# A change to a kernel

A Trainium2 kernel in raw Bass. Each change is traced through the code before it is run; then its result is given, and at the end why.

## The inputs

From the reference program:

~~~python
kernel_name = 'mk_xattn_ffn_d2_seqx_r4_72fc23'
~~~

The reference program's inputs, by name, type and shape:

~~~text
x: float32 [4, 512, 256]
ctx_1024: float32 [4, 512, 256]
L0_xattn_Wq: float32 [256, 256]
L0_xattn_bq: float32 [256]
L0_xattn_Wk: float32 [256, 256]
L0_xattn_bk: float32 [256]
L0_xattn_Wv: float32 [256, 256]
L0_xattn_bv: float32 [256]
L0_xattn_Wo: float32 [256, 256]
L0_xattn_bo: float32 [256]
L0_ffn_W_up: float32 [1024, 256]
L0_ffn_W_down: float32 [256, 1024]
L0_ffn_W_q: float32 [512, 256]
L0_ffn_keys: float32 [4, 64, 2, 64]
L0_ffn_down_embed: float32 [1024, 256]
L0_ffn_up_embed: float32 [1024, 256]
L1_xattn_Wq: float32 [256, 256]
L1_xattn_Wk: float32 [256, 256]
L1_xattn_Wv: float32 [256, 256]
L1_ffn_ln_gamma: float32 [256]
L1_ffn_ln_beta: float32 [256]
L1_ffn_gate_w: float32 [8, 256]
L1_ffn_w1: float32 [8, 512, 256]
L1_ffn_w2: float32 [8, 256, 512]
~~~

## The kernel

This version passes the check below. Parts that the changes do not touch are left out, as marked.

~~~python
from collections import Counter, namedtuple
from contextlib import ExitStack
import numpy as np
import concourse.bass as bass
from concourse import mybir
ALU = mybir.AluOpType
ACT = mybir.ActivationFunctionType
AX = mybir.AxisListType.X
F32 = mybir.dt.float32
F32R = mybir.dt.float32r
F16 = mybir.dt.float16
U32 = mybir.dt.uint32
P = 128
B, T, D = 4, 512, 256
# ... lines 15 to 18 left out
NU = NG * TT
# ... lines 20 to 27 left out
LASTU = B * NU
# ... lines 29 to 37 left out
NE = 1024
EC = NE // P
RH, NK, RD = 4, 64, 64
# ... lines 41 to 43 left out
NTL = B * TT
# ... lines 45 to 50 left out
NTOK = B * T
CAP = NTOK
NTILE = (2 * NTOK - ME) // P + ME
XROWS = ME * CAP + NTILE * P
# ... lines 55 to 82 left out
        at, n = TAB[name]
# ... lines 84 to 105 left out
FINISH = {**whole({20: ("on", 0), 21: ("on", 1)}), **halves(23, "wo")}
FINISH_2 = {**whole({20: ("on", 0), 21: ("on", 1)}), **halves(22, "wo")}
FINISH_LAST = whole({21: ("on", 0), 22: ("on", 1), 23: ("wo", 0), 24: ("wo", 1)})
# ... lines 109 to 117 left out
BUSY = {LASTU + 5: 2, LASTU + 13: 3}
STEPS = (range(-HG, LASTU + 9), range(-HG, LASTU + 18))
# ... lines 120 to 123 left out
def attention_jobs():
    n, count, table, at, turn, last = 0, {"a": 0, "d": 0}, [], {}, Counter(), {}
# ... lines 126 to 133 left out
    for L in range(2):
        steps = {}
        def add(U, kind, b, i, half=None):
# ... lines 137 to 143 left out
            elif L == 0 and U > LASTU:
# ... lines 145 to 160 left out
        def add_keys(U, half):
            banks = next_pair() if L or U < LATE else (2 + 2 * half, 3 + 2 * half)
            done = 2 * (LASTU * L + U) + half + 1
# ... lines 164 to 169 left out
        for kind, i in FIRST if L == 0 else ():
            add("first", kind, 0, i)
        for U in STEPS[L]:
# ... lines 173 to 184 left out
            scores = [("s", n // (4 * NU), n % (4 * NU), None) for n in range(scored, min(scored + more, 4 * LASTU), 2)]
            scored += more
            if 0 <= U < LASTU:
# ... lines 188 to 190 left out
            if 0 <= U < LASTU:
# ... lines 192 to 194 left out
            if U >= 6 and U % 4 == 2 and U - 6 < LASTU:
# ... lines 196 to 204 left out
            if U % 4 == 1 and 1 < U < LASTU - 3:
# ... lines 206 to 208 left out
def front_order():
    order = []
    for s in range(NTL + 3):
        if 0 <= s - 3 < NTL:
            order += [("at", s - 3, 0), ("at", s - 3, 1)]
        if s + 2 < NTL:
            order.append(("sim", s + 2, 0))
# ... lines 216 to 232 left out
class Own:
    def __init__(self, eng, sem):
        self.eng, self.sem, self.k = eng, sem, 0
    def __call__(self, ins):
        ins.then_inc(self.sem, 1)
        self.k += 1
    def wait(self):
        self.eng.wait_ge(self.sem, self.k)
def build(nc, a, out):
    ctx = ExitStack()
    with ctx:
        sb = lambda name, shape, dt=F32: ctx.enter_context(nc.sbuf_tensor(name, shape, dt))
        sem = lambda name: ctx.enter_context(nc.semaphore(name))
        rows = nc.dram_tensor("qk_rows", (2, B, 4, 3, P, T), F32, kind="Internal").ap()
        xg = nc.dram_tensor("expert_rows", (XROWS, XW), F32, kind="Internal").ap()
        yg = nc.dram_tensor("expert_out", (2 * NTOK, D), F32, kind="Internal").ap()
        wx = nc.dram_tensor("expert_weights_split", (ME, P, EW), F32, kind="Internal").ap()
        w_first = sb("w_first", [P, 4, KC, D])
        wo = w_first[:, 3]
        wq, wk, wv = [[w_first[:, i], sb(f"w{name}1", [P, KC, D])] for i, name in enumerate("qkv")]
# ... lines 253 to 292 left out
        eb = lambda name, shape, dt=F32: early.enter_context(nc.sbuf_tensor(name, shape, dt))
# ... lines 294 to 298 left out
        ctxT = eb("ctxT", [P, 2, KC, T])
        xnT = eb("xnT", [P, KC, T])
# ... lines 301 to 307 left out
        wdown_e = eb("wdown_e", [P, KC, NE])
# ... lines 309 to 365 left out
        simcat = [xnT[:, i, :] for i in range(2)]
# ... lines 367 to 371 left out
        wide = ([pt[:, 2 * i:2 * i + 2, :].rearrange("p a t -> p (a t)") for i in range(4)]
                + [moe_w[:, i // 2, (i % 2) * NE:(i % 2 + 1) * NE] for i in range(4)]
                + [w_first[:, 2 * i:2 * i + 2].rearrange("p a k d -> p (a k d)") for i in range(2)] + [wff1[:, 0]])
        weight = lambda n, h: wide[sum(KEEP[:h]) + n % KEEP[h]]
        s64 = one_row[:, 1, :].bitcast(F32).rearrange("p (r h i j) -> p r h i j", r=2, h=RH, i=8)
        e64 = wdown_e[:, 1, 0:768].rearrange("p (r h i j) -> p r h i j", r=RING, h=RH, i=8)
        accT = xn[:].rearrange("p t d -> p (t d)")
        ffh = [on[:].rearrange("p t d -> p (t d)"), wff1[:, 1]]
        half_of = lambda buf, i: buf[:, 4 * i:4 * i + 4, :].rearrange("p a t -> p (a t)")
        ff1s = [half_of(sq, i).rearrange("p (k n) -> p k n", k=KC) for i in range(2)]
        downs = [half_of(sk, i).rearrange("p (k n) -> p k n", k=KC) for i in range(2)]
        wst_hl = [wst[:, i].rearrange("p (w i n) -> p w i n", w=2, i=2) for i in range(2)]
        raw = [moe_w[:, i].rearrange("p (w n) -> p w n", w=2) for i in range(2)]
        col = lambda name: tab[:, TAB[name][0]:sum(TAB[name])]
        st_rows = pt[:, 0:2, :]
        st_dist = pt[:, 3, 0:P]
# ... lines 388 to 398 left out
        table, at, jobs, emptied, keys = attention_jobs()
        front = {item: n for n, item in enumerate(front_order())}
# ... lines 401 to 404 left out
        s_x = [sem(f"x_in{b}") for b in range(B)]
        s_ctx = [sem(f"ctx_in{i}") for i in range(2)]
        s_wk = sem("key_weights_in"); s_wqk = sem("query_weights_in"); s_w = sem("weights_in"); s_late = sem("late_weights_in"); s_ci = sem("consts_in")
        s_selin = sem("selector_in"); s_sel = sem("selector_ready")
        s_conv = sem("consts_ready"); s_ms = sem("memsets_done"); s_fps = sem("first_pairs_psum"); s_fpl = sem("first_pairs_high"); s_fp = sem("first_pairs_stacked"); s_fb = sem("first_pairs_bias_in"); s_wf = sem("first_weights_arranged")
        s_wrl = sem("wret_split"); s_gi = sem("gate_weights_scaled"); s_wr = sem("ret_weights_in"); s_dk = sem("first_key_rows_written"); s_rows_in = sem("row_patterns_in"); s_crow = sem("const_rows_ready"); s_crowp = sem("const_rows_ready_later"); s_one = sem("one_row_ready"); s_rowin = sem("one_rows_in")
        s_bo_bc = sem("bo_ready"); s_va0 = sem("v_pads_ready")
        s_lnv = sem("ln_var"); s_lnd = sem("ln_sd"); s_rstd = sem("ln_rstd"); s_ln = sem("ln_out"); s_ln0 = sem("ln_out_first")
        s_job = sem("job_psum"); s_jd = sem("job_emptied_dve"); s_ja = sem("job_emptied_act")
        s_hi = sem("qk_high"); s_dw = sem("rows_written"); s_ld = [sem(f"stack_in{g}") for g in range(NG)]
        s_mr = [sem(f"max_rows_in{i}") for i in range(2)]
        s_st = sem("scoresT_psum"); s_e = sem("probs_ready")
        s_pv = sem("pv_psum"); s_near = sem("near_bias_applied"); s_nr = sem("near_bias_ready"); s_oT = sem("o_copied"); s_xb = sem("x_plus_bo"); s_res = sem("residual_added")
        s_n1 = sem("ln1_out"); s_wh = sem("weights_hi"); s_wl = sem("down_weights_split"); s_wl2 = sem("up_weights_split")
        s_front = sem("front_psum"); s_fe = sem("front_emptied"); s_xsl = sem("x_split")
        s_top = sem("top8_ready"); s_small = sem("top8_exp"); s_rz = sem("top8_sum"); s_cl = sem("clamped_pairs"); s_wc = sem("clamped_weight")
        s_tl = sem("sim_lo")
        s_S = sem("logit_psum"); s_pe = sem("p_exp"); s_pm = sem("p_masked")
        s_hd = sem("hd_psum"); s_u = sem("u_ready"); s_w4 = sem("expert_weights"); s_sum = sem("heads_added"); s_pown = sem("pool_own")
        s_f = sem("ff_psum"); s_fs = sem("ff_silu"); s_pre = sem("first_rows_low"); s_fd = sem("ff_down"); s_yu = sem("y_up"); s_x2 = sem("x2_ready")
        s_bh = sem("first_tiles_high"); s_v1 = sem("ln1_seed"); s_r1 = sem("ln1_rstd"); s_cn = sem("first_norm_out"); s_v2 = sem("ln2_seed"); s_r2 = sem("ln2_rstd")
        s_zero = sem("expert_rows_zeroed"); s_tab = sem("tables_in");
        s_raw = [sem(f"raw_weights_in{i}") for i in range(2)]
        s_wsp = sem("expert_weights_split"); s_wxo = [sem(f"expert_weights_out{i}") for i in range(2)]; s_wx = [sem(f"expert_in{e}") for e in range(ME)]
        s_seed = sem("ln3_seed"); s_rs3 = sem("ln3_rstd"); s_ln3 = sem("ln3_out")
        s_gm = sem("gate_shifted"); s_ge = sem("gate_exp"); s_pick = sem("experts_picked"); s_nb = sem("last_norm_bias")
        s_row = sem("sim_rows_ready"); s_rows = sem("expert_rows_known"); s_sent = [sem(f"rows_sent{i}") for i in range(2)]
        s_tile = sem("tile_tables"); s_xr = [sem(f"tile_in{i}") for i in range(3)]
        s_t1 = sem("tile_turned"); s_xh = sem("tile_hi"); s_xl = sem("tile_split")
        s_up = sem("up_psum"); s_gelu = sem("gelu_ready"); s_t2 = sem("gelu_turned")
        s_gh = sem("gelu_hi"); s_gl = sem("gelu_split"); s_dn = sem("down_psum")
        s_meta = sem("tile_rows_out"); s_y = sem("y_scaled"); s_yo = [sem(f"y_sent{i}") for i in range(3)]
        s_yin = [sem(f"y_in{i}") for i in range(4)]; s_fin = sem("out_ready")
        s_o = sem("out_stored")
        s_own = sem("dve_own")
# ... lines 440 to 444 left out
        tokens_of = lambda job: slice(0, T) if job.half is None else slice(T // 2 * job.half, T // 2 * (job.half + 1))
        tokens = lambda v: v.rearrange("(t p) d -> p t d", p=P)
        block = ctx.enter_context(nc.Block())
        @block.sync
        def _(sp):
            def load_ctx(L, b):
                if L == 0 and b >= 2:
                    sp.wait_ge(s_job, at[0, "v", b - 2, 1].n + 1)
                if L == 1 and b < 2:
                    sp.wait_ge(s_job, at[0, "v", b + 2, 1].n + 1)
                if L == 1 and b == 2:
                    sp.wait_ge(s_front, front["v", 0, 1] + 1)
                if L == 1 and b == 3:
                    sp.wait_ge(s_job, at[1, "v", 1, 1].n + 1)
                sp.dma_start(ctxT[:, b % 2], kcut(a["ctx"][b])).then_inc(s_ctx[b % 2], 16)
            def write_rows(L, b, kind, s):
                j = 2 * (kind == "k") + s
                if L and b == 0:
# ... lines 463 to 470 left out
            def load_stacks(L, b, g):
                if b:
                    sp.wait_ge(s_st, 2 * (LASTU * L + NU * (b - 1) + 4 * g + 3) + 2)
# ... lines 474 to 506 left out
            def attention(L):
                for U in STEPS[L]:
                    for b in range(B):
# ... lines 510 to 518 left out
                        if b + 2 < B and u == NEXT_CTX[L][b]:
                            load_ctx(L, b + 2)
            sp.dma_start(x_tok[:, 0], tokens(a["x"][0])).then_inc(s_x[0], 16)
            load_ctx(0, 0)
# ... lines 523 to 531 left out
            load_ctx(0, 1)
# ... lines 533 to 545 left out
            load_max(0, 0, 0)
            sp.wait_ge(s_crowp, 4)
            for g in range(2, NG):
                for s in range(2):
                    stack(0, 0, g, s, sk)
                    stack(0, 0, g, s, sq)
            sp.dma_start(st_sel, a["c_sel"]).then_inc(s_selin, 16)
            attention(0)
            load_ctx(1, 0)
            load_ctx(1, 1)
            xg_rows = xg.rearrange("(p k) w -> p k w", p=P)
            for i in range(4):
                n = XROWS // P
                k0, k1 = n * i // 4, n * (i + 1) // 4
                sp.dma_start(xg_rows[:, k0:k1, :], zero[:].unsqueeze(1).broadcast_to([P, k1 - k0, XW])).then_inc(s_zero, 16)
            first_rows()
            attention(1)
            sp.wait_ge(s_st, 4 * LASTU)
            sp.wait_ge(s_pv, 2 * LASTU)
            def last_expert(e, parts):
                n = EW // 4
                at_e = (ME - 1 - e) * EW
                for i in parts:
                    sp.dma_start(wexp[:, at_e + i * n:at_e + (i + 1) * n].bitcast(F32), wx[e, :, i * n:(i + 1) * n]).then_inc(s_wx[e], 16)
# ... lines 570 to 584 left out
            for i in range(3):
                sp.wait_ge(s_yo[i], 16 * len(range(i, NTILE, 3)))
            for b in range(B):
                for i in range(2):
                    sp.dma_start(yfin[:, b, i], tokens(yg[NTOK * i + T * b:NTOK * i + T * (b + 1), :])).then_inc(s_yin[b], 16)
# ... lines 590 to 594 left out
        def _(pool):
# ... lines 596 to 601 left out
            for dst, src in (
                (bo_bc[:], a["bo"].rearrange("(a n) -> a n", a=1).broadcast_to([P, D])), (bvc[:], a["bv"]),
                (gw[:, :, 0:ME], kcut(a["gate"])), (gcol[:, 0:KC], a["gamma"]),
                (gcol[:, KC:2 * KC], a["beta"]), (wo[:], kcut(a["wo0"])),
# ... lines 606 to 618 left out
            def wret_low(k):
                pool.wait_ge(s_ja, at[0, "wr", 0, k].done)
                pool.tensor_tensor(wret[:, 1, k, :], wret_full[:, k, :], wret[:, 0, k, :].bitcast(F32), ALU.subtract).then_inc(s_wrl, 1)
            def bias_out():
                pool.wait_ge(s_ja, at[0, "gb", 0, 0].done)
                pool.tensor_tensor(bo_bc[:], bo_full, bo_bc[:], ALU.add).then_inc(s_bo_bc, 1)
            def norm(L, b, blocks=range(TT)):
# ... lines 626 to 629 left out
                else:
                    pool.wait_ge(s_job, at[L, "xt", b - 1, 1].n + 1)
                for t in blocks:
                    pool.tensor_scalar(xn[:, t, :], x_tok[:, b, t, :], mv[:, b, t, 0:1], rstd[:, b, t:t + 1],
                                       ALU.subtract, ALU.mult).then_inc(s_ln, 1)
# ... lines 635 to 670 left out
            def split_low(e, i2):
                i = e % 2
                pool.wait_ge(s_wsp, 3 * e + 1)
                pool.tensor_tensor(wst_hl[i][:, i2, 1], raw[i][:, i2], wst_hl[i][:, i2, 0].bitcast(F32), ALU.subtract).then_inc(s_wsp, 1)
# ... lines 675 to 689 left out
            def late_weights(i):
                dst, src = (
                    (wdown_e[:], kcut(a["down_e"])), (wff1[:], kcut(a["ff1"])), (wup_e[:], kcut(a["up_e"])), (wff2[:], kcut(a["ff2"])),
                    (last_up[:], a["up_e"][NE - 1:NE, :].broadcast_to([P, D])),
                    (wk[1][:], kcut(a["wk1"])), (wv[1][:], kcut(a["wv1"])), (wq[1][:], kcut(a["wq1"])),
# ... lines 695 to 700 left out
            for U in range(LASTU):
# ... lines 702 to 733 left out
            def rstd1_newton(n):
# ... lines 735 to 737 left out
                for i in range(NEWTON):
                    own(pool.tensor_tensor(half, dst, dst, ALU.mult))
                    own.wait()
                    own(pool.tensor_tensor(half, half, var, ALU.mult))
                    own.wait()
                    own(pool.tensor_scalar(half, half, -0.5, 1.5, ALU.mult, ALU.add))
                    own.wait()
                    own(pool.tensor_tensor(dst, dst, half, ALU.mult))
                    own.wait()
                pool.sem_inc(s_r1, 1)
            rstd1_newton(0)
            pool.wait_ge(s_wl, 1)
            pool.wait_ge(s_wh, 2)
            pool.tensor_tensor(ff1s[1], wff1[:], ff1s[0].bitcast(F32), ALU.subtract).then_inc(s_wl2, 1)
            def clamped_pairs(n):
                r = n % RING
                pool.wait_ge(s_rz, n + 1)
                if n >= RING:
# ... lines 756 to 780 left out
            pool.wait_ge(s_wl, 1)
# ... lines 782 to 809 left out
            def norm3(b):
# ... lines 811 to 813 left out
                for t in range(TT):
                    pool.tensor_scalar(pay[:, b % 2, t, 0:D], x_tok[:, b, t, :], mv3[:, t, 0:1], rs3[:, 0, t:t + 1],
                                       ALU.subtract, ALU.mult).then_inc(s_ln3, 1)
            def send_rows(b, blocks):
# ... lines 818 to 820 left out
                for t in blocks:
                    for s in range(2):
                        pool.indirect_dma_start(xg, bass.IndirectOffsetOnAxis(ap=rowi[:, b, s, t:t + 1], axis=0), pay[:, b % 2, t, :], None,
                                                bounds_check=XROWS - 1, oob_is_err=False).then_inc(s_sent[b % 2], 16)
            norm(1, 1)
            for U in STEPS[1]:
                if U >= 6 and U % 4 == 2 and U - 6 < LASTU - 4:
# ... lines 828 to 848 left out
                if U in range(41, 57, 2):
                    if U == 41:
                        pool.wait_ge(s_job, at[1, "v", B - 1, 1].n + 1)
                        pool.wait_ge(s_dw, rows_out(2 * B))
                    load_expert(2 + (U - 41) // 8, (U - 41) // 2 % 4)
            for j in range(NTILE):
                if j == 0:
                    pool.wait_ge(s_tile, 1)
                pool.wait_ge(s_meta, j + 1)
                pool.wait_ge(s_y, j + 1)
                pool.indirect_dma_start(yg, bass.IndirectOffsetOnAxis(ap=dest[:, j:j + 1], axis=0), yo[:, j % 3, :], None,
                                        bounds_check=2 * NTOK - 1, oob_is_err=False).then_inc(s_yo[j % 3], 16)
        @block.scalar
        def _(act):
            for dst, src in ((wk[0][:], kcut(a["wk0"])), (bqk[:, 1, :], a["bk"])):
                act.dma_start(dst, src).then_inc(s_wk, 16)
            for dst, src in ((wq[0][:], kcut(a["wq0"])), (bqk[:, 0, :], a["bq"]), (wv[0][:], kcut(a["wv0"]))):
                act.dma_start(dst, src).then_inc(s_wqk, 16)
            def empty(L, job):
                act.wait_ge(s_job, job.n + 1)
                src = ps[:, job.bank, :]
                if job.kind == "xt":
                    act.copy(xnT[:, job.i, :], src).then_inc(s_ja, 1)
                if job.kind == "on":
                    if L == 0 and job.b == B - 1 and job.i == 0:
                        act.wait_ge(s_top, 2)
                    act.copy(xnT[:, job.i, :], src).then_inc(s_ja, 1)
                if job.kind == "nx":
                    if job.i == 0:
                        act.wait_ge(s_dw, rows_out(B))
                    act.copy(xst[job.i][:, 0].rearrange("p k t -> p (k t)"), src).then_inc(s_bh, 1)
                if job.kind == "nt":
                    act.copy(turned[job.i][:, 0], src).then_inc(s_bh, 1)
                if job.kind == "gt":
                    act.copy(xnT3[:, job.i, :], src).then_inc(s_ja, 1)
                if job.kind == "wr":
                    act.copy(wret[:, 0, job.i, :], src)
                    act.copy(wret_full[:, job.i, :], src).then_inc(s_ja, 1)
                if job.kind == "gb":
                    act.copy(bo_full, src[:, 0:D])
                    act.copy(gbc[:], src[:, D:D + 2 * ME].rearrange("p (i e) -> p i e", i=2)).then_inc(s_ja, 1)
                if job.kind == "v":
# ... lines 891 to 895 left out
                    ins.then_inc(s_ja, 1)
# ... lines 897 to 911 left out
            def attention(L):
# ... lines 913 to 921 left out
                for U in STEPS[L]:
                    Ug = LASTU * L + U
# ... lines 924 to 928 left out
                    if L == 0 and U == LASTU:
                        act.wait_ge(s_late, 16 * 8)
                        act.wait_ge(s_wxo[1], 16 * ME // 2)
                        act.copy(downs[0], wdown_e[:]).then_inc(s_wh, 1)
                    if U >= 5 and U % 4 == 1 and U - 5 < LASTU:
                        n = (Ug - 5) // 4
                        act.wait_ge(s_pv, 4 * n + 4)
                        if U > 5:
                            act.wait_ge(s_job, at[L, "ot", (U - 9) // NU, (U - 9) % NU // 4].n + 1)
                        act.copy(oT[:], ps[:, OBANK, :]).then_inc(s_oT, 1)
                    if L == 0 and U == LASTU + 1:
                        expand(0, 0)
                        expand(0, 1)
                        small_exp(0)
                        expand(0, 2)
                        expand(0, 3)
                    if L == 0 and U == 0:
                        act.wait_ge(s_nr, 1)
                        act.wait_ge(s_crowp, 4)
                    if L == 0 and U in (3, 4):
                        cols = slice(NX * YK * (U - 3), NX * YK * (U - 2))
                        act.wait_ge(s_selin, 16)
                        act.copy(sel[:, cols], st_sel[:, cols]).then_inc(s_sel, 1)
                    if L == 0 and U == 24:
                        act.copy(one_row[0:1, 0, :].rearrange("p (a t) -> p a t", t=P), ones[0:1, :].unsqueeze(1).broadcast_to([1, T // P, P])).then_inc(s_one, 1)
                    if L == 1 and U >= 30 and U % NU == 14 and U < 30 + LASTU:
                        act.wait_ge(s_gm, (U - 30) // NU + 1)
                        act.activation(ee[:], lg2[:], ACT.Exp).then_inc(s_ge, 1)
                    if L == 1 and U == LASTU + 14:
# ... lines 958 to 962 left out
                    for half in range(2):
                        if 0 <= U < LASTU:
# ... lines 965 to 993 left out
            for i, dst in enumerate((sk, sq)):
                act.copy(dst[:, 0:2, :], st_rows[:, i:i + 1, :].broadcast_to([P, 2, T])).then_inc(s_crow, 1)
            act.wait_ge(s_wk, 16 * 2)
            def front_copy(dst, item, func=ACT.Copy):
                act.wait_ge(s_front, front[item] + 1)
                act.activation(dst, ps[:, FRONT, :], func).then_inc(s_fe, 1)
# ... lines 1000 to 1004 left out
            def sim_copy(n):
                act.wait_ge(*(s_job, at[0, "nt", 0, n - 2].n + 1) if n < 4 else (s_front, front["T", n - 2, 0] + 1))
                act.wait_ge(s_top, n - 1)
                front_copy(simcat[n % 2], ("sim", n, 0))
# ... lines 1009 to 1012 left out
            def expand(n, h):
                act.wait_ge(s_S, RH * n + h + 1)
                if h == 0:
                    act.wait_ge(s_top, n + 1)
                if n >= KEEP[h]:
                    act.wait_ge(*((s_sum, 3 * (n - KEEP[h]) + {2: 1, 0: 2, 1: 3}[h]) if h < 3
                                  else (s_front, front["at", n - KEEP[h], 1] + 1)))
                if (n, h) == (2, 3):
                    act.wait_ge(s_wl2, 1)
# ... lines 1022 to 1039 left out
            act.copy(ff1s[0], wff1[:]).then_inc(s_wh, 1)
# ... lines 1041 to 1049 left out
            def first_values(i):
                act.wait_ge(s_front, front["v", 0, i] + 1)
                for h in range(2):
                    ins = act.activation(v_aug[:, 0, 2 * i + h, :, 0:DH], ps[:, FRONT, h * D:(h + 1) * D].rearrange("p (h c) -> p h c", c=DH), ACT.Relu)
                ins.then_inc(s_fe, 1)
            def first_xt(i):
                act.wait_ge(s_front, front["cx", 0, i] + 1)
                act.copy(xnT[:, :, 2 * P * i:2 * P * (i + 1)], ps[:, FRONT, :].rearrange("p (k t) -> p k t", k=KC)).then_inc(s_fe, 1)
            for s in range(NTL):
# ... lines 1059 to 1062 left out
                    weights_half(s - 3, 0)
                if s:
                    expand(s, 2)
                if s >= 3:
                    weights_half(s - 3, 1)
                if s:
                    small_exp(s)
                    expand(s, 3)
                if s + 2 < NTL:
                    sim_copy(s + 2)
                if s == 15:
                    first_values(0)
                if s % 2 and (s + 3) // 2 < NTL // 2:
                    x_high((s + 3) // 2)
                if s in (13, 14):
                    row_high("k", s - 13)
                if s == 15:
# ... lines 1080 to 1101 left out
            def tile_hi(j):
# ... lines 1103 to 1105 left out
                act.copy(xhl[:, j % 2, 0, :], ps[:, j % 2, 0:D]).then_inc(s_xh, 1)
# ... lines 1107 to 1111 left out
            def gelu_hi(j):
# ... lines 1113 to 1115 left out
                act.copy(ghl[:, j % 2, 0, :], ps[:, 4 + j % 2, :]).then_inc(s_gh, 1)
            def scale(j):
                act.wait_ge(s_dn, j + 1)
                act.wait_ge(s_meta, j + 1)
                if j >= 3:
                    act.wait_ge(s_yo[j % 3], 16 * (j // 3))
# ... lines 1122 to 1133 left out
        def _(pe):
            def emptied_by(job):
                pe.wait_ge({"a": s_ja, "d": s_jd, "e": s_e}[job.by], job.done)
# ... lines 1137 to 1145 left out
            def extra(L, job, part):
                b, i = job.b, job.i
                dst = ps[:, job.bank, :]
                if part == 0:
                    bank_free(job)
                if job.kind in ("xt", "on", "gt") and part == 0:
                    src = {"xt": xn, "on": on, "gt": x_tok[:, b]}[job.kind]
                    if job.kind == "on":
                        pe.wait_ge(s_jd, at[L, "ot", b, NG - 1].done)
                    for t in range(TT):
                        if job.kind == "xt" and i == 0:
                            pe.wait_ge(s_ln if b else s_ln0, TT * ((B - 1) * L + b - 1 if b else L) + t + 1)
                        if job.kind == "gt" and i == 0 and t == 0:
                            pe.wait_ge(s_res, NG * (b + 1))
                        ins = pe.transpose(dst[:, t * P:(t + 1) * P], src[:, t, i * P:(i + 1) * P], ident[:])
                    ins.then_inc(s_job, 1)
                if job.kind == "gl" and part == 0:
                    pe.wait_ge(s_ja, at[1, "gt", b, 1].done)
# ... lines 1164 to 1167 left out
                    ins.then_inc(s_job, 1)
                if job.kind == "wr" and part == 0:
# ... lines 1170 to 1175 left out
                    ins.then_inc(s_job, 1)
                if job.kind == "gb" and part == 0:
                    pe.wait_ge(s_gi, 1)
                    for k in range(KC):
                        ins = pe.matmul(dst[:, 0:D], bv_wide[:, k, :], wo[:, k, :], start=(k == 0), stop=(k == KC - 1))
# ... lines 1181 to 1183 left out
                    ins.then_inc(s_job, 1)
                if job.kind == "nx" and part == 0:
                    pe.wait_ge(s_n1, 2 * i + 2)
# ... lines 1187 to 1189 left out
                    ins.then_inc(s_job, 1)
                if job.kind == "ns" and part == 0:
# ... lines 1192 to 1195 left out
                    ins.then_inc(s_job, 1)
                if job.kind == "nt" and part == 0:
# ... lines 1198 to 1200 left out
                    ins.then_inc(s_job, 1)
                if job.kind == "rk" and part == 0:
# ... lines 1203 to 1207 left out
                    ins.then_inc(s_job, 1)
                if job.kind in "kq":
                    w, src = (wk, ctxT[:, b % 2]) if job.kind == "k" else (wq, xnT)
                    if part == 0 and i == 0 and job.kind == "k":
                        pe.wait_ge(s_ctx[b % 2], 16 * (2 * L + b // 2 + 1))
                    if part == 0 and job.kind == "q":
                        pe.wait_ge(s_ja, at[L, "xt", b, 1].done)
                    tok = tokens_of(job)
                    ins = pe.matmul(dst[:, tok], w[L][:, part, i * P:(i + 1) * P], src[:, part, tok], start=(part == 0), stop=(part == 1))
                    if part:
                        ins.then_inc(s_job, 1)
                if job.kind in ("v", "wo"):
                    w, src = (wv[L], ctxT[:, b % 2]) if job.kind == "v" else (wo, xnT)
                    if job.kind == "wo" and part == 0:
                        pe.wait_ge(s_ja, at[L, "on", b, 1].done)
                    t = 2 * i + part
                    if job.half in (None, part):
                        for k in range(KC):
                            ins = pe.matmul(dst[:, part * D:(part + 1) * D], src[:, k, t * P:(t + 1) * P], w[:, k, :], start=(k == 0), stop=(k == KC - 1))
                        if part or job.half is not None:
                            ins.then_inc(s_job, 1)
            def score(L, job):
# ... lines 1230 to 1240 left out
                ins.then_inc(s_job, 1)
# ... lines 1242 to 1254 left out
            def values(L, U):
                b, u = divmod(U, NU)
                g, c = divmod(u, TT)
                Ug = LASTU * L + U
# ... lines 1259 to 1262 left out
                if u == 0 and (b or L == 0):
                    pe.wait_ge(s_ja, at[L, "v", b, 1].done)
# ... lines 1265 to 1272 left out
            def turn_out(L, job):
# ... lines 1274 to 1277 left out
                ins.then_inc(s_job, 1)
# ... lines 1279 to 1281 left out
            def turn_max(L, job):
# ... lines 1283 to 1285 left out
                pe.transpose(ps[0:HG * TT, job.bank, 0:P], negmax[:, n % 2, :], ident[:]).then_inc(s_job, 1)
            def first_pairs(kind):
                which, src = (1, ctxT[:, 0]) if kind == "k" else (0, xnT)
# ... lines 1289 to 1292 left out
            def attention(L):
# ... lines 1294 to 1306 left out
                for job in table[L]["first"]:
                    if job.kind == "k" and job.i == 1:
                        pe.wait_ge(s_conv, 2)
                        pe.wait_ge(s_wqk, 16 * 3)
                        pe.wait_ge(s_ja, at[0, "xt", 0, 1].done)
# ... lines 1312 to 1316 left out
                for U in STEPS[L]:
                    if L and U in BUSY:
                        keep_busy(BUSY[U])
                    if L == 0 and U == LASTU + 1:
                        pe.wait_ge(s_e, 2 * LASTU)
                        for bank in range(2, 6):
                            emptied_by(last_in(0, bank, LASTU + 1))
                        pe.wait_ge(s_sel, 2)
                        logits(0, 0)
                        logits(0, 1)
                    if L == 0 and U == LASTU + 4:
                        for bank in (0, 1):
                            emptied_by(last_in(0, bank, LASTU + 1))
                        hidden(0)
                        logits(0, 2)
                        logits(0, 3)
                    jobs = table[L][U]
                    around = [job for job in jobs if L == 0 and U == -1 and job.kind == "v"]
                    scores = [job for job in jobs if job.kind == "s"]
                    extras = [job for job in jobs if job not in around and job.kind in ("xt", "k", "q", "v", "on", "wo", "gt", "gl", "rk", "wr", "gb", "nx", "ns", "nt")]
                    by_key = 0 <= U < LASTU
                    if by_key:
                        scores_by_key(L, U, 0)
                    if L and U == 0:
# ... lines 1341 to 1355 left out
                    if 1 <= U <= LASTU:
# ... lines 1357 to 1367 left out
            def front_free(item):
                n = front[item]
                if n:
                    pe.wait_ge(s_fe, n)
# ... lines 1372 to 1384 left out
            def turn_norm(p):
                front_free(("xt", p, 0))
                pe.wait_ge(s_n1, 2 * p + 2)
# ... lines 1388 to 1391 left out
            def similarity(n):
                front_free(("sim", n, 0))
                pe.wait_ge(*x_split(n // 2))
                tok = slice((n % 2) * P, (n % 2 + 1) * P)
                for k in range(KC):
                    ins = products(ps[:, FRONT, :], lambda i: xst[n // 2 % 4][:, i, k, tok], lambda j: wret[:, j, k, :], k == 0, k == KC - 1)
                ins.then_inc(s_front, 1)
            def turn_sim(n):
                front_free(("T", n, 0))
                pe.wait_ge(s_fe, front["sim", n, 0] + 1)
                for h in range(RH):
                    ins = pe.transpose(ps[:, FRONT, h * P:(h + 1) * P], simcat[n % 2][:, 2 * NK * h:2 * NK * (h + 1)], ident[:])
                ins.then_inc(s_front, 1)
            def hidden(n):
                pe.wait_ge(s_wl, 1)
                pe.wait_ge(*x_split(n // 2))
                if n:
                    pe.wait_ge(s_u, RH * n)
                tok = slice((n % 2) * P, (n % 2 + 1) * P)
                for j in range(2):
                    for k in range(KC):
                        ins = products(ps[:, j, :], lambda i: xst[n // 2 % 4][:, i, k, tok], lambda i: downs[i][:, k, 512 * j:512 * (j + 1)],
                                       k == 0, k == KC - 1)
                ins.then_inc(s_hd, 1)
            def logits(n, h):
                dst = pair_free(("S", n, h))
                if h == 0:
                    pe.wait_ge(*t_split(n))
                for j in range(2):
                    for i in range(2):
                        ins = pe.matmul(dst[:, j, :], turned[n % 2][:, i, h * P:(h + 1) * P], sel[:, NX * YK * j:NX * YK * (j + 1)], start=(i == 0), stop=(i == 1))
                ins.then_inc(s_S, 1)
# ... lines 1424 to 1429 left out
            def add_experts(n, cs):
                for c in cs:
                    if c % 4 == 0:
                        pe.wait_ge(s_fe, front["at", n, c // 4] + 1)
# ... lines 1434 to 1437 left out
            def ff_up(g):
                dst = pair_free(("ff", g, 0))
                pe.wait_ge(s_wl2, 1)
# ... lines 1441 to 1469 left out
            def first_projection(kind, i):
                front_free((kind, 0, i))
                w, src = (wk, ctxT[:, 0]) if kind == "k" else (wq, xnT)
                if kind == "k" and i == 0:
                    pe.wait_ge(s_ctx[0], 16 * 3)
                if kind == "q" and i == 0:
                    pe.wait_ge(s_fe, front["cx", 0, 1] + 1)
# ... lines 1477 to 1479 left out
            def first_values(i):
                front_free(("v", 0, i))
                for h in range(2):
                    t = 2 * i + h
                    for k in range(KC):
                        ins = pe.matmul(ps[:, FRONT, h * D:(h + 1) * D], ctxT[:, 0, k, t * P:(t + 1) * P], wv[1][:, k, :], start=(k == 0), stop=(k == KC - 1))
# ... lines 1486 to 1489 left out
                for k in range(KC):
                    for t in range(2):
                        ins = pe.transpose(ps[:, FRONT, k * 2 * P + t * P:k * 2 * P + (t + 1) * P], xnb[:, t, k * P:(k + 1) * P], ident[:])
                ins.then_inc(s_front, 1)
            for s in range(NTL):
                y = s - 3
                if s:
                    hidden(s)
                    logits(s, 0)
                    logits(s, 1)
                if y >= 0:
                    turn_weights(y, 0)
                    ff_down(y, 0)
                if s:
                    logits(s, 2)
                if y >= 0:
                    turn_weights(y, 1)
                    ff_down(y, 1)
                if s:
                    logits(s, 3)
                if y >= 0:
                    add_experts(y, range(0, 3))
                if s == 15:
                    first_values(0)
                if s == 0:
                    pe.wait_ge(s_jd, at[0, "wo", B - 1, 1].done)
                if s + 2 < NTL:
                    similarity(s + 2)
                if s == 15:
                    first_values(1)
                if y >= 0:
                    add_experts(y, range(3, 6))
                if s % 2 and (s + 3) // 2 < NTL // 2:
                    turn_norm((s + 3) // 2)
                if s in (13, 14):
# ... lines 1525 to 1592 left out
        def _(dve):
# ... lines 1594 to 1622 left out
            def empty(L, job):
                dve.wait_ge(s_job, job.n + 1)
# ... lines 1625 to 1631 left out
                if job.kind in ("k", "q"):
# ... lines 1633 to 1636 left out
                    dve.scalar_tensor_tensor(out=hl[:, j, 1, tok], in0=src[:, tok], scalar=0.0 if L else bqk[:, which, i:i + 1], in1=hl[:, j, 0, tok].bitcast(F32),
                                             op0=ALU.max if L else ALU.add, op1=ALU.subtract).then_inc(s_jd, 1)
                if job.kind == "nx":
                    dve.wait_ge(s_bh, (1, 4)[i])
                    dve.tensor_tensor(xst[i][:, 1].rearrange("p k t -> p (k t)"), src,
                                      xst[i][:, 0].rearrange("p k t -> p (k t)").bitcast(F32), ALU.subtract).then_inc(s_jd, 1)
                if job.kind == "ns":
                    dve.tensor_copy(simcat[i], src).then_inc(s_jd, 1)
                if job.kind == "nt":
                    dve.wait_ge(s_bh, 2 + i)
                    dve.tensor_tensor(turned[i][:, 1], src, turned[i][:, 0].bitcast(F32), ALU.subtract).then_inc(s_jd, 1)
# ... lines 1648 to 1670 left out
                if job.kind == "wo":
# ... lines 1672 to 1675 left out
            def attention(L):
# ... lines 1677 to 1685 left out
                for U in STEPS[L]:
# ... lines 1687 to 1700 left out
                    if L == 0 and 0 <= b < 3 and part in (0, 1):
                        if part == 0:
                            dve.wait_ge(s_jd, at[0, "wo", b, 1].done)
# ... lines 1704 to 1710 left out
                    if L == 0 and U in (54, 57):
                        norm1_first((U - 54) // 3)
                    if L == 0 and U in (59, 61):
                        top8((U - 59) // 2)
                    if L == 0 and U == LASTU:
                        root_seed(rstd1[:, TT:3 * TT], mv1[:, TT:3 * TT, 1], root[:, 0, 0:2 * TT]).then_inc(s_v1, 1)
                    if L == 0 and U == LASTU + 1:
                        dve.wait_ge(s_wh, 1)
                        dve.tensor_tensor(downs[1], wdown_e[:], downs[0].bitcast(F32), ALU.subtract).then_inc(s_wl, 1)
                    if L == 0 and U == LASTU + 4:
                        mask(0, 0)
                        mask(0, 1)
                        times_hidden(0, 0)
                        mask(0, 2)
                        times_hidden(0, 1)
                        norms8(0)
                        mask(0, 3)
                        times_hidden(0, 2)
                        times_hidden(0, 3)
                    if L == 1 and U == LASTU:
# ... lines 1731 to 1754 left out
            def first_pairs(kind):
# ... lines 1756 to 1760 left out
                for e in range(2):
                    n = 2 * (1 - which) + e
                    dve.wait_ge(s_fpl, n + 1)
                    for s in range(2):
                        r = slice(HALF * s, HALF * s + BROW)
                        dve.scalar_tensor_tensor(out=(sk if which else sq)[r, e, :], in0=ps[r, 2 + n, :], scalar=bfirst[r, which, 0, e:e + 1],
                                                 in1=first_high[r, n, :].bitcast(F32), op0=ALU.add, op1=ALU.subtract).then_inc(s_fp, 1)
            def norm1_first(p):
                dve.wait_ge(s_job, at[0, "xt", B - 1, 1].n + 1)
                dve.wait_ge(s_jd, at[0, "wo", 0, 1].done)
                for t in range(2 * p, 2 * p + 2):
                    dve.tensor_scalar(xnb_first[p][:, t % 2, :], x_tok[:, 0, t, :], mv1[:, t, 0:1], rstd1[:, t:t + 1], ALU.subtract, ALU.mult).then_inc(s_n1, 1)
# ... lines 1773 to 1775 left out
            def side_top8(n):
# ... lines 1777 to 1779 left out
                dve.wait_ge(*(s_jd, at[0, "ns", 0, n].done) if n < 2 else (s_fe, front["sim", n, 0] + 1))
                sim = simcat[n % 2].rearrange("p (h s k) -> p h s k", h=RH, s=2)
                for h in range(RH):
                    for s in range(2):
                        own(dve.max(sxy[:, r, h, s, :], sim[:, h, 1 - s]))
# ... lines 1785 to 1788 left out
            def pair_top8(n):
                r = n % RING
                sim = simcat[n % 2].rearrange("p (h s k) -> p h s k", h=RH, s=2)
                for h in range(RH):
                    own(dve.max_index(ix8[:, h, :], sxy[:, r, h, 0, :], sim[:, h, 1]))
# ... lines 1794 to 1798 left out
                own(dve.tensor_tensor(ex[:, r, 0:2 * RH, :], both, both[:, :, 0:1].broadcast_to([P, 2 * RH, 8]), ALU.subtract))
# ... lines 1800 to 1804 left out
                own(dve.tensor_tensor(ex[:, r, 2 * RH:3 * RH, :], v8[:, r], v8[:, r, :, 0:1].broadcast_to([P, RH, 8]), ALU.subtract))
                own.wait()
                dve.sem_inc(s_top, 1)
# ... lines 1808 to 1818 left out
            def first_norm():
                dve.wait_ge(s_rstd, 1)
                for t in range(TT):
                    dve.tensor_scalar(xn[:, t, :], x_tok[:, 0, t, :], mv[:, 0, t, 0:1], rstd[:, 0, t:t + 1],
                                      ALU.subtract, ALU.mult).then_inc(s_ln0, 1)
# ... lines 1824 to 1847 left out
            def gate_logits(job, src):
# ... lines 1849 to 1852 left out
                dve.tensor_tensor(lg[:], src[:, :, 0:ME], lg2[:], ALU.subtract).then_inc(s_jd, 1)
# ... lines 1854 to 1856 left out
            def gate_top(b):
# ... lines 1858 to 1861 left out
                dve.tensor_tensor(lg2[:], lg[:], mx8[:, :, 0:1].broadcast_to([P, TT, ME]), ALU.subtract).then_inc(s_gm, 1)
# ... lines 1863 to 1897 left out
            def tile_tables():
# ... lines 1899 to 1901 left out
                own_wait(dve.tensor_tensor(cnt[:], base[:], col("base"), ALU.subtract))
# ... lines 1903 to 1913 left out
                own_wait(dve.tensor_tensor(tile_s[:], col("tile"), tile_s[:], ALU.subtract))
# ... lines 1915 to 1922 left out
                own_wait(dve.tensor_scalar(skip[:], skip[:], float(4 * NTOK), None, ALU.mult))
# ... lines 1924 to 1940 left out
            def norm1(p):
                dve.wait_ge(s_r1, 1 + p // (3 * TT // 2))
                if p > 2:
                    dve.wait_ge(s_front, front["xt", p - 1, 0] + 1)
                for i in range(2):
                    n = 2 * p + i
                    dve.tensor_scalar(xnb[:, i, :], x_tok[:, n // TT, n % TT, :], mv1[:, n, 0:1], rstd1[:, n:n + 1], ALU.subtract, ALU.mult).then_inc(s_n1, 1)
            def x_low(p):
                dve.wait_ge(s_fe, front["xt", p, 0] + 1)
                dve.tensor_tensor(xst[p % 4][:, 1].rearrange("p k t -> p (k t)"), ps[:, FRONT, :],
                                  xst[p % 4][:, 0].rearrange("p k t -> p (k t)").bitcast(F32), ALU.subtract).then_inc(s_xsl, 1)
            def turned_low(n):
                dve.wait_ge(s_fe, front["T", n, 0] + 1)
                dve.tensor_tensor(turned[n % 2][:, 1], ps[:, FRONT, :], turned[n % 2][:, 0].bitcast(F32), ALU.subtract).then_inc(s_tl, 1)
# ... lines 1955 to 2004 left out
            dve.wait_ge(s_jd, at[0, "wo", B - 1, 1].done)
            def row_low(kind, i):
                dve.wait_ge(s_fe, front[kind, 0, i] + 1)
                j = 2 * (kind == "k") + i
                dve.scalar_tensor_tensor(out=hl[:, j, 1], in0=ps[:, FRONT, :], scalar=0.0, in1=hl[:, j, 0].bitcast(F32),
                                         op0=ALU.max, op1=ALU.subtract).then_inc(s_pre, 1)
            def first_cx(i):
                dve.wait_ge(s_front, front[("cx", 0, 0) if i else ("xt", NTL // 2 - 1, 0)] + 1)
                for t in range(2 * i, 2 * i + 2):
                    dve.tensor_scalar(xnb[:, t % 2, :], x_tok[:, 0, t, :], mv[:, 0, t, 0:1], rstd[:, 0, t:t + 1], ALU.subtract, ALU.mult).then_inc(s_cn, 1)
# ... lines 2015 to 2061 left out
            def tile_low(j):
                dve.wait_ge(s_xh, j + 1)
                dve.tensor_tensor(xhl[:, j % 2, 1, :], ps[:, j % 2, 0:D], xhl[:, j % 2, 0, :].bitcast(F32), ALU.subtract).then_inc(s_xl, 1)
            def gelu_low(j):
                dve.wait_ge(s_gh, j + 1)
                dve.tensor_tensor(ghl[:, j % 2, 1, :], ps[:, 4 + j % 2, :], ghl[:, j % 2, 0, :].bitcast(F32), ALU.subtract).then_inc(s_gl, 1)
            def tile_dest(j):
# ... lines 2069 to 2072 left out
                own_wait(dve.tensor_scalar(second[:, j:j + 1], x[:, D + ME + 1:D + ME + 2], tile_e[:, j:j + 1], float(NTOK), ALU.not_equal, ALU.mult))
# ... lines 2074 to 2126 left out
~~~

## The check

Each version is built for the chip and then run in the instruction-level simulator with its race detector on. The run must end, and the outputs must be finite and agree with the reference within bounds. A version can fail by a data race, a semaphore race, a deadlock, NaN or inf, wrong values, a read of memory that it has not written, or a refusal by the build. The simulator fills memory that was never written with NaN and refuses most reads of bytes that still belong to an earlier tile.

## Change 1, to the kernel above

~~~diff
--- before.py
+++ after.py
@@ -857,7 +857,7 @@
                 pool.wait_ge(s_meta, j + 1)
                 pool.wait_ge(s_y, j + 1)
                 pool.indirect_dma_start(yg, bass.IndirectOffsetOnAxis(ap=dest[:, j:j + 1], axis=0), yo[:, j % 3, :], None,
-                                        bounds_check=2 * NTOK - 1, oob_is_err=False).then_inc(s_yo[j % 3], 16)
+                                        bounds_check=2 * NTOK - 1, oob_is_err=False, compute_op=ALU.add).then_inc(s_yo[j % 3], 16)
         @block.scalar
         def _(act):
             for dst, src in ((wk[0][:], kcut(a["wk0"])), (bqk[:, 1, :], a["bk"])):
~~~

### Trace

1. The diff has one hunk. In the pool block's last loop, `for j in range(NTILE)`, the indirect scatter into `yg` gains `compute_op=ALU.add`. It touches the DRAM tensor `yg` ("expert_out", shape `(2 * NTOK, D)`, F32, kind Internal), the source `yo[:, j % 3, :]`, the indices `dest[:, j:j + 1]` and the semaphores `s_yo[j % 3]`. Shapes, waits and increments stay the same.

2. Legality of the operand. The DMA is issued from `pool`, so it is SWDGE. The Trainium skill's DMA page says per-element accumulate during DMA is for SWDGE only, on GpSimd, and it speaks of indirect scatter with accumulate-add as a form that runs. Source and destination are both F32, unless `yo` is typed otherwise on a left-out line; the scatter was already accepted with it. The engine and dtype give no ground for a refusal.

3. Sizes. NTOK = B * T = 4 * 512 = 2048, so `yg` has 4096 rows of 256 floats. NTILE = (4096 - ME) // 128 + ME; ME's line is left out. With ME = 8, for example, it is 31 + 8 = 39 tiles. Each token has two picks, row `NTOK * i + token`, so the 4096 rows each receive one valid write. Padding entries are steered past `bounds_check=2 * NTOK - 1` by `skip`, multiplied by `float(4 * NTOK)`, with `oob_is_err=False`; those are dropped. The printed part of `tile_dest` supports this: `float(NTOK), ALU.not_equal, ALU.mult` chooses the second half.

4. What does the accumulate read? Before the change a write replaced each row. Now each row is read, `yo` is added and the sum is written. Question: who puts zero into `yg` beforehand? The declaration is `yg = nc.dram_tensor("expert_out", ..., kind="Internal").ap()`, with no initial value. The printed zeroing loop in sync is `sp.dma_start(xg_rows[:, k0:k1, :], zero[:]...).then_inc(s_zero, 16)`, four pieces for i = 0..3, covering `xg`'s XROWS // P rows per partition. It targets `xg` alone. The only printed accesses of `yg` are this scatter and the read `tokens(yg[NTOK * i + T * b:NTOK * i + T * (b + 1), :])`. In the passing version no zeroing of `yg` is needed, because every row is overwritten.

5. First trip, j = 0: `pool.wait_ge(s_tile, 1)`, `s_meta >= 1`, `s_y >= 1`, then the scatter of up to 128 rows. The destination rows were never written on any printed line, so the read half of the accumulate meets memory that the simulator fills with NaN. Middle trip, for example j = 20: slot 2, other rows, equally unwritten, since each valid row is named once. The last trip is the same. Left-out lines could hold a write of `yg`, but the passing program has no use for one.

6. Does this show up as a refused read or as NaN? DRAM is filled with NaN when never written, and NaN + y = NaN. `yg` would hold NaN, `yfin` would load it, and the final sum, signalled on `s_fin`, would put NaN into `out`. A check on memory reads could stop the run earlier, at the accumulate itself or at the load of `yfin`. The stated rule for never-written memory is the NaN fill; the stated refusal concerns bytes that belong to an earlier tile, and no earlier tile owns `yg`. So the NaN form is the one the printed rules lead to.

7. Ordering. Does the added read create a race? Consecutive scatters j and j + 1 can both be in flight, with separate semaphores `s_yo[j % 3]`. The DMA page warns that an accumulate beside another access of the same bytes loses updates unless the earlier DMA's semaphore is waited for. The valid rows of different j are disjoint by step 3, so the bytes do not meet in fact. A race detector that treats an indirect destination as the whole of `yg` would already have had write against write between these scatters in the passing code; whether it treats an accumulate otherwise is not settled by the printed lines. This remains a secondary possibility.

8. Semaphores and waits. The increment of 16 per scatter is unchanged. Act's `scale` still waits `s_yo[j % 3] >= 16 * (j // 3)` before it reuses a `yo` slot, and sync still waits `16 * len(range(i, NTILE, 3))` before loading `yfin`. No count moves, so there is neither a hang nor a new semaphore ambiguity.

9. Weighing. The certain fault on every schedule is the accumulate onto `yg` rows that no printed line initialises: the `s_zero` loop covers only `xg`. The NaN passes through addition to the scattered rows and onward to the output. Reporting it as a read of unwritten memory is the nearest alternative, and a race over overlapping scatters is less likely. The forecast is NaN in the output.

Verdict before the run: it produces NaN or inf (chance of passing: 3 in 100).

### Result

The version produced NaN or inf.

~~~text
NonfiniteError: expert_out has 131072 nan elements, 100%
~~~

## Trying a fix

Steps 4 to 6 found it: the accumulate reads `yg`, which nothing fills. "expert_out" is `yg`; 131072 = T * D = 512 * 256, likely one load into `yfin`, all NaN. A repair must zero `yg` and order that before the first scatter.

~~~diff
--- before.py
+++ after.py
@@ -437,4 +437,5 @@
         s_yin = [sem(f"y_in{i}") for i in range(4)]; s_fin = sem("out_ready")
         s_o = sem("out_stored")
+        s_yzero = sem("expert_out_zeroed")
         s_own = sem("dve_own")
         NQK, NW, NLATE, NCI = 2, 6, 9, 2
@@ -554,4 +555,7 @@
             load_ctx(1, 0)
             load_ctx(1, 1)
+            yg_rows = yg.rearrange("(p k) d -> p k d", p=P)
+            sp.dma_start(yg_rows, zero[:, 0:D].unsqueeze(1).broadcast_to([P, 2 * NTOK // P, D])).then_inc(s_yzero, 16)
+            sp.wait_ge(s_yzero, 16)
             xg_rows = xg.rearrange("(p k) w -> p k w", p=P)
             for i in range(4):
@@ -855,4 +859,5 @@
                 if j == 0:
                     pool.wait_ge(s_tile, 1)
+                    pool.wait_ge(s_yzero, 16)
                 pool.wait_ge(s_meta, j + 1)
                 pool.wait_ge(s_y, j + 1)
~~~

Each valid row starts at zero and receives one addend, so the sums equal the old writes. Its own semaphore leaves the counts of `s_zero` alone, and the wait in sync ends the read of `zero` before the `xg` pieces. The wait cannot deadlock, as the DMA depends on no later work. Remaining risks are the race detector on accumulates in flight together and one more semaphore. Chance of passing: 86 in 100.

The patched version passed the check.

The run confirms that zeroing `yg`, ordered before the first scatter, removes the NaN with the accumulate kept; the patched version was not run on a chip. The patch cures the fault. Its wait in sync also holds the `xg` pieces back until the `yg` zeroing has landed. No run tested either wait on `s_yzero` alone. That each row gets one addend rests on left-out lines.

## Why change 1 failed

The deciding rule is that an accumulating DMA reads its destination and adds to it (the Trainium skill, DMA page), together with the check's NaN fill of unwritten memory. Before the change the plain write protected these lines: a row's old content did not matter. A chip would be harmed too (not run): the initial value plus the addend lands in the row, so whatever HBM held would enter the result.

The trace in hindsight. The forecast was right, and steps 4 and 5 decided it. Step 6 says the sum "would put NaN into `out`"; the report names the tensor behind `yg` instead, so it likely came at the `yfin` load, before the final sum, an earlier stop that step 6 allowed. The result settles its doubt between refusal and NaN.

Step 3's 39 tiles rests on an assumed ME = 8, and its one write per row on left-out index lines; step 6's final sum is also left out. The race of step 7 was not reported, and the patched version passed with accumulating scatters under the same waits between them. The check thus saw no race there in its run.

To carry over. When a DMA is changed from a plain write to an accumulate, check that all the bytes it adds to hold the intended starting value, written and ordered before the first accumulate on them.
